# A change to a kernel

A Trainium2 kernel in raw Bass. Each change is traced through the code before it is run; then its result is given, and at the end why.

## The inputs

From the reference program:

~~~python
kernel_name = 'mk_gnn_ffn_d1_gnn_r64_a4e554'
~~~

The reference program's inputs, by name, type and shape:

~~~text
x: float32 [10000, 768]
src: int32 [5000]
dst: int32 [5000]
L0_gnn_W1: float32 [768, 768]
L0_gnn_a_src1: float32 [8, 96]
L0_gnn_a_dst1: float32 [8, 96]
L0_gnn_b1: float32 [768]
L0_gnn_W2: float32 [768, 768]
L0_gnn_a_src2: float32 [1, 768]
L0_gnn_a_dst2: float32 [1, 768]
L0_gnn_b2: float32 [768]
L0_ffn_gate_w: float32 [768, 8]
L0_ffn_w1: float32 [8, 768, 48]
L0_ffn_b1: float32 [8, 1, 48]
L0_ffn_w2: float32 [8, 48, 768]
L0_ffn_b2: float32 [8, 1, 768]
~~~

## The kernel

This version passes the check below. Parts that the changes do not touch are left out, as marked.

~~~python
from contextlib import ExitStack
import concourse.bass as bass
from concourse import mybir
ALU = mybir.AluOpType
ACT = mybir.ActivationFunctionType
AX = mybir.AxisListType
F32 = mybir.dt.float32
F32R = mybir.dt.float32r
BF16 = mybir.dt.bfloat16
I32 = mybir.dt.int32
P = 128
N, D = 10000, 768
E = 5000
KC = D // P
HEADS, HC = 8, 96
HR = P // HEADS
GE = 512
TG = GE // P
ET = -(-E // P)
EP = ET * P
EG = EP // GE
NG = -(-N // GE)
EXPERTS, HID = 8, 48
FH = EXPERTS * HID
FC = FH // P
HB = 80
HALF = D // 2
RW = D + 1
SLOPE = 0.2
# ... lines 30 to 32 left out
def wait(eng, sem, value):
    if isinstance(value, int) and value <= 0:
        return
    eng.wait_ge(sem, value)
# ... lines 37 to 42 left out
    def sb(self, name, shape, dt=F32):
        return self.ctx.enter_context(self.nc.sbuf_tensor(self.phase + name, shape, dt))
    def ps(self, name, shape=(P, 512), dt=F32):
        return self.ctx.enter_context(self.nc.psum_tensor(self.phase + name, list(shape), dt))
    def sem(self, name):
        self.made.append(self.ctx.enter_context(self.nc.semaphore(self.phase + name)))
        return self.made[-1]
# ... lines 50 to 63 left out
    s["ident"] = k.sb("ident", [P, P])
# ... lines 65 to 70 left out
    s["headmap"] = k.sb("headmap", [HEADS, P])
# ... lines 72 to 87 left out
        w2raw = k.sb("w2raw", [P, KC, D])
# ... lines 89 to 96 left out
        before = k.sb("before", [P, 2 * P])
        rows_before = k.sb("rows_before", [HB, HB])
        ones = k.sb("ones", [HB, P])
# ... lines 100 to 119 left out
        masks = k.sb("masks", [ET, 2, P])
# ... lines 121 to 127 left out
            k.sem("s_" + n) for n in ("key", "col", "w1", "av", "w2", "b", "iota", "prep", "dve", "oh", "sorted", "row",
                                      "rowst", "win", "maskst", "pn", "prod", "red", "split", "id", "vec", "hm", "edge",
                                      "onehot", "count", "node", "total", "off", "first", "run", "table", "got", "read",
                                      "last", "tri", "own")]
# ... lines 132 to 355 left out
def softmax_steps(dve, b, sem, g, np_, mask, mask_in, x_read):
    def first():
        dve.wait_ge(*mask_in)
        dve.wait_ge(sem["e_out"], g + 1)
        if sem["carry"](g):
            wait(dve, sem["z"], g)
            dve.tensor_copy(b["m"][:, 0:1], b["m"][:, GE:GE + 1])
        dve.scalar_tensor_tensor(b["e"][:], b["e"][:], SLOPE, b["e"][:], ALU.mult, ALU.max).then_inc(sem["lrelu"], 1)
        dve.wait_ge(sem["lrelu"], g + 1)
        dve.tensor_tensor_scan(b["m"][:, 1:GE + 1], mask[:, 0, :], b["e"][:], b["m"][:, 0:1],
                               ALU.min, ALU.max).then_inc(sem["m"], 1)
        dve.wait_ge(sem["m"], g + 1)
        wait(dve, *x_read)
        dve.tensor_tensor(b["x"][:, 1, :], b["e"][:], b["m"][:, 1:GE + 1], ALU.subtract)
        dve.tensor_tensor(b["x"][:, 0, :], b["m"][:, 0:GE], b["m"][:, 1:GE + 1], ALU.subtract).then_inc(sem["diff"], 1)
        dve.wait_ge(sem["diff"], g + 1)
        dve.scalar_tensor_tensor(b["x"][:, 0, :], b["x"][:, 0, :], 0.0, mask[:, 1, :], ALU.min,
                                 ALU.add).then_inc(sem["x"], 1)
    def second():
        dve.wait_ge(sem["exp"], g + 1)
        if sem["carry"](g):
            dve.tensor_copy(b["z"][:, 0:1], b["z"][:, GE:GE + 1]).then_inc(sem["zc"], 1)
            dve.wait_ge(sem["zc"], g)
        dve.tensor_tensor_scan(b["z"][:, 1:GE + 1], b["x"][:, 0, :], b["x"][:, 1, :], b["z"][:, 0:1],
                               ALU.mult, ALU.add).then_inc(sem["z"], 1)
        dve.wait_ge(sem["z"], g + 1)
        dve.tensor_tensor(b["x"][:, 0, :], b["x"][:, 0, :], b["z"][:, 0:GE], ALU.mult)
        dve.tensor_scalar(b["r"][:], b["z"][:, 1:GE + 1], 1e-16, None, ALU.add).then_inc(sem["zz"], 1)
        dve.wait_ge(sem["zz"], g + 1)
        dve.reciprocal(b["r"][:], b["r"][:]).then_inc(sem["rz"], 1)
        dve.wait_ge(sem["rz"], g + 1)
        dve.tensor_tensor(b["x"][:], b["x"][:], b["r"][:].unsqueeze(1).broadcast_to([np_, 2, GE]),
                          ALU.mult).then_inc(sem["ab"], 1)
    return first, second
def softmax_kit(k, np_):
    b = {"m": k.sb("run_max", [np_, GE + 1]), "z": k.sb("run_sum", [np_, GE + 1]), "e": k.sb("logit", [np_, GE]),
         "x": k.sb("expo", [np_, 2, GE]), "r": k.sb("rcp", [np_, GE])}
    sem = {n: k.sem("s_sm_" + n) for n in ("e_out", "lrelu", "m", "diff", "x", "exp", "zc", "z", "zz", "rz", "ab")}
    return b, sem
def gat_layer_1(nc, a, d, s):
    with ExitStack() as ctx:
        k = Kit(nc, ctx, "a_")
        xt = k.sb("xt", [P, 2, 2, KC, GE], F32R)
        xd = k.sb("xd", [P, 2, KC, 2 * P], F32R)
        raw = k.sb("raw", [P, 8, D])
        msg = k.sb("msg", [P, 2, GE])
        agg = k.sb("agg", [P, 2, GE])
# ... lines 403 to 405 left out
        rows = k.sb("rows", [P, 2, TG, P])
        ab = k.sb("ab", [P, 2, 2, GE])
        carry = k.sb("carry", [P, KC])
        mask = k.sb("mask", [HEADS, 2, 2, GE])
        b, sem = softmax_kit(k, HEADS)
# ... lines 411 to 422 left out
        T = [k.ps("p_t0"), k.ps("p_t1")]
        H = [k.ps("p_h0"), k.ps("p_h1")]
        LG, EX, AS, RO = k.ps("p_lg"), k.ps("p_ex"), k.ps("p_as"), k.ps("p_ro")
        raw_in, st, mask_in = k.sems("s_raw", 8), k.sems("s_st", 2), k.sems("s_mask", 2)
# ... lines 427 to 429 left out
            k.sem("s_" + n) for n in ("pos_ready", "passed_p", "passed_v", "pos_in", "staged", "stat", "mvr", "vv",
                                      "pw", "ln", "normed", "turned", "hi_out", "lo_out", "dlog", "lg_done",
                                      "ab_ex", "ab_out", "h_done", "msg_done", "agg_done", "car", "neg_done",
                                      "elu_done", "g_done", "tail_done", "rows_out", "as_done", "as_out", "st_as",
                                      "dflt", "init")]
        sem["carry"] = lambda g: not (isinstance(g, int) and g == 0)
# ... lines 436 to 445 left out
        def _(pool):
# ... lines 447 to 452 left out
            def gather(G, u):
                for j in (2 * u, 2 * u + 1):
                    q = 8 * G + j
                    wait(pool, turned, 2 * q - 14)
                    pool.tensor_copy(stage[:, j:j + 1], s["gidx"][:, bass.ds(q, 1)]).then_inc(staged, 1)
                    carried_wait(pool, passed_p, staged, q + 1)
                    pool.indirect_dma_start(raw[:, j, :], None, a["x"],
                                            bass.IndirectOffsetOnAxis(ap=stage[:, j:j + 1], axis=0)).then_inc(raw_in[j], 16)
                    pool.indirect_dma_start(pstage[:, j:j + 1], None, d["node_pos"],
                                            bass.IndirectOffsetOnAxis(ap=stage[:, j:j + 1], axis=0)).then_inc(pos_in, 16)
# ... lines 463 to 515 left out
                wait(sp, sem["ab"], g - 1)
# ... lines 517 to 554 left out
        def _(act):
            def normalise(G, u):
                r = 4 * G + u
                act.wait_ge(ln, r + 1)
                for n in range(2):
                    act.activation(raw[:, 2 * u + n, :], raw[:, 2 * u + n, :], ACT.Identity,
                                   bias=nmr[:, u % 2, n:n + 1], scale=rstd[:, u % 2, n:n + 1]).then_inc(normed, 1)
            def high(G, W, j):
                q = 8 * G + j
                if j in (0, 1):
                    wait(act, dlog, 2 * G)
                elif j in (2, 3):
                    act.wait_ge(dlog, 2 * G + 1)
                else:
                    wait(act, h_done, 6 * G - 6)
                for h in range(2):
                    act.wait_ge(turned, 2 * q + h + 1)
                    if j < 4:
                        out = xd[:, 0, 3 * h:3 * h + 3, (j % 2) * P:(j % 2 + 1) * P]
                    else:
                        out = xt[:, W, 0, 3 * h:3 * h + 3, (j - 4) * P:(j - 3) * P]
                    act.activation(out, T[h][:, 0:3 * P].rearrange("p (k j) -> p k j", k=3), ACT.Copy).then_inc(hi_out, 1)
            def logit_copy(G):
                act.wait_ge(lg_done, G + 1)
                wait(act, sem["ab"], G)
                act.activation(b["e"][:], LG[0:HEADS, :], ACT.Copy).then_inc(sem["e_out"], 1)
# ... lines 581 to 583 left out
            def ab_copy(g, w):
                wait(act, agg_done, 6 * g - 6)
                act.wait_ge(ab_ex, 2 * g + 1)
                act.activation(ab[:, w, 0, :], EX[:], ACT.Copy).then_inc(ab_out, 1)
                act.wait_ge(ab_ex, 2 * g + 2)
                act.activation(ab[:, w, 1, :], LG[:], ACT.Copy).then_inc(ab_out, 1)
# ... lines 590 to 654 left out
        def _(dve):
# ... lines 656 to 668 left out
            def low(G, W, j):
                q = 8 * G + j
                for h in range(2):
                    dve.wait_ge(hi_out, 2 * q + h + 1)
                    if j < 4:
                        v = xd[:, :, 3 * h:3 * h + 3, (j % 2) * P:(j % 2 + 1) * P]
                    else:
                        v = xt[:, W, :, 3 * h:3 * h + 3, (j - 4) * P:(j - 3) * P]
                    dve.tensor_tensor(v[:, 1], T[h][:, 0:3 * P].rearrange("p (k j) -> p k j", k=3), v[:, 0].bitcast(F32),
                                      ALU.subtract).then_inc(lo_out, 1)
            def scan_chunk(g, w, m):
                c = 6 * g + m
                if m == 0:
                    dve.wait_ge(ab_out, 2 * g + 2)
                dve.wait_ge(h_done, c + 1)
                dve.tensor_tensor(msg[:, m % 2, :], H[m % 2][:], ab[:, w, 1, :], ALU.mult).then_inc(msg_done, 1)
                wait(dve, elu_done, c - 1)
                wait(dve, pos_ready, c - 1)
                dve.wait_ge(msg_done, c + 1)
                dve.tensor_tensor_scan(agg[:, m % 2, :], ab[:, w, 0, :], msg[:, m % 2, :], carry[:, m:m + 1],
                                       ALU.mult, ALU.add).then_inc(agg_done, 1)
                dve.wait_ge(agg_done, c + 1)
                dve.tensor_copy(carry[:, m:m + 1], agg[:, m % 2, GE - 1:GE]).then_inc(car, 1)
                wait(dve, g_done, c - 1)
                dve.tensor_scalar(pos_part[:, m % 2, :], agg[:, m % 2, :], bm1[:, m:m + 1], -1.0, ALU.add,
                                  ALU.max).then_inc(pos_ready, 1)
            def softmax(G, W, loaded):
                return softmax_steps(dve, b, sem, G, HEADS, mask[:, W, :, :], (mask_in[W], loaded), (ab_ex, 2 * G))
            dve.wait_ge(init, 1)
            dve.tensor_scalar(bm1[:], s["b1col"][:], -1.0, None, ALU.add)
            dve.tensor_scalar(bdef[:, 1, :], s["b1col"][:], 0.0, None, ALU.min).then_inc(dflt, 1)
            dve.wait_ge(dflt, 2)
            dve.scalar_tensor_tensor(bdef[:, 0, :], bdef[:, 1, :], -1.0, bdef[:, 0, :], ALU.add, ALU.add).then_inc(dflt, 1)
            moments(0, 0)
            for u in range(4):
                if u < 3:
                    moments(0, u + 1)
                low(0, 0, 2 * u)
                low(0, 0, 2 * u + 1)
            first_, second_ = softmax(0, 0, 16)
            moments(1, 0)
            first_()
            moments(1, 1)
            second_()
            def body(g, w, nxt, chain):
                for m in range(6):
                    if nxt and 1 <= m <= 4:
                        low(g + 1, 1 - w, 2 * m - 1)
                    if nxt and m == 0:
                        low(g + 1, 1 - w, 0)
                    if nxt and m < 2:
                        moments(g + 1, m + 2)
                    if chain and m == 4:
                        moments(g + 2, 0)
                        moments(g + 2, 1)
                    if nxt and m == 4:
                        first_, second_ = softmax(g + 1, 1 - w, 8 * g + (24 if w else 16))
                        first_()
                    if nxt and 1 <= m < 4:
                        low(g + 1, 1 - w, 2 * m)
                    scan_chunk(g, w, m)
                    if nxt and m == 4:
                        second_()
            groups(dve, body)
        @block.tensor
        def _(pe):
            def turn(G, j):
                q = 8 * G + j
                pe.wait_ge(normed, q + 1)
                for h in range(2):
                    wait(pe, lo_out, 2 * q + h - 1)
                    for kk in range(3):
                        mm = pe.transpose(T[h][:, kk * P:(kk + 1) * P],
                                          raw[:, j, (3 * h + kk) * P:(3 * h + kk + 1) * P], s["ident"][:])
                    mm.then_inc(turned, 1)
            def passes(out, lhs, rhs, start, stop, lint=False):
                for i, (x, y) in enumerate(((0, 0), (1, 0), (0, 1))):
                    mm = pe.matmul(out, lhs(x), rhs(y), start=start and i == 0, stop=stop and i == 2, skip_group_check=lint)
                return mm
            def dst_logits(G, hh):
                pe.wait_ge(lo_out, 16 * G + 4 * hh + 4)
                if hh == 0:
                    wait(pe, ab_out, 2 * G)
                for kk in range(KC):
                    mm = passes(LG[0:HEADS, hh * 2 * P:(hh + 1) * 2 * P], lambda i: s["v1"][:, 1, i, kk, :],
                                lambda i: xd[:, i, kk, :], hh == 0 and kk == 0, False, True)
                mm.then_inc(dlog, 1)
            def src_logits(G, W):
                pe.wait_ge(lo_out, 16 * G + 16)
                for kk in range(KC):
                    mm = passes(LG[0:HEADS, :], lambda i: s["v1"][:, 0, i, kk, :], lambda i: xt[:, W, i, kk, :],
                                False, kk == KC - 1, True)
                mm.then_inc(lg_done, 1)
            def spread(g):
                pe.wait_ge(sem["ab"], g + 1)
                pe.matmul(EX[:], s["headmap"][:], b["x"][:, 0, :], start=True, stop=True).then_inc(ab_ex, 1)
                pe.matmul(LG[:], s["headmap"][:], b["x"][:, 1, :], start=True, stop=True).then_inc(ab_ex, 1)
            def products(g, w, m, part):
                c = 6 * g + m
                if part == 0:
                    wait(pe, msg_done, c - 1)
                for kk in (range(0, 3), range(3, KC))[part]:
                    mm = passes(H[m % 2][:], lambda i: s["w1s"][:, i, kk, m * P:(m + 1) * P],
                                lambda i: xt[:, w, i, kk, :], kk == 0, kk == KC - 1, True)
                if part == 1:
                    mm.then_inc(h_done, 1)
            def tail(g, m):
# ... lines 776 to 780 left out
                for t in range(TG):
                    mm = pe.matmul(AS[:, 2 * t:2 * t + 2], g1[:, m % 2, t * P:(t + 1) * P], s["v2"][:, m, :], start=(m == 0 and t == 0),
                                   stop=(m == 5), skip_group_check=True)
                if m == 5:
                    mm.then_inc(as_done, 1)
                for t in range(TG):
                    mm = pe.transpose(RO[:, t * P:(t + 1) * P], g1[:, m % 2, t * P:(t + 1) * P], s["ident"][:])
                mm.then_inc(tail_done, 1)
            pe.wait_ge(dflt, 3)
            for m in range(KC):
                mm = pe.matmul(AS[0:1, 0:2], bdef[:, 0, m:m + 1], s["v2"][:, m, :], start=(m == 0), stop=(m == KC - 1))
            mm.then_inc(dflt, 1)
            pe.wait_ge(dflt, 5)
            for j in range(8):
                turn(0, j)
                if j in (1, 3):
                    dst_logits(0, j // 2)
            src_logits(0, 0)
            def body(g, w, nxt, chain):
                for m in range(6):
                    products(g, w, m, 0)
                    if nxt and m in (1, 2):
                        dst_logits(g + 1, m - 1)
                    if nxt and m < 4:
                        turn(g + 1, 2 * m)
                    if nxt and m == 4:
                        src_logits(g + 1, 1 - w)
                    products(g, w, m, 1)
                    if m == 0:
                        spread(g)
                    if m >= 2:
                        tail(g, m - 2)
                    elif not (isinstance(g, int) and g == 0):
                        tail(g - 1, m + 4)
                    if nxt and m < 4:
                        turn(g + 1, 2 * m + 1)
            groups(pe, body)
            tail(EG - 1, 4)
            tail(EG - 1, 5)
def gat_layer_2(nc, a, d, s):
    with ExitStack() as ctx:
        k = Kit(nc, ctx, "b_")
# ... lines 823 to 836 stand in the diff
        w2s = k.sb("w2s", [P, 2, KC, D], F32R)
        weights = k.sb("weights", [P, KC, D])
        w1raw = weights[:, 0:FC, :].rearrange("p m n -> p (m n)").rearrange("p (k h u) -> p k h u", h=EXPERTS, u=HID)
        w2raw = weights[:, FC:2 * FC, :]
        T = [k.ps("p_t0"), k.ps("p_t1")]
# ... lines 842 to 851 stand in the diff
            with eng.Fori(0, (EG - 4) // 2) as i:
                body(2 * i + 1, 1, True, True)
                body(2 * i + 2, 0, True, True)
            body(EG - 3, (EG - 3) % 2, True, True)
            body(EG - 2, EG % 2, True, False)
# ... lines 857 to 865 stand in the diff
                carried_wait(pool, passed_p, staged, g + 1)
                for j in range(TG):
                    pool.indirect_dma_start(dlog[:, w, j:j + 1], None, d["dst_logit"],
# ... lines 869 to 915 stand in the diff
                             a["L0_gnn_W2"][h * HC:(h + 1) * HC, :].rearrange("(m r) n -> r m n", r=HR)).then_inc(w2_in, 16)
            mask_load(1, 1)
            sp.dma_start(bias[:], a["L0_gnn_b2"].partition_broadcast(P)).then_inc(bias_in, 16)
            sp.dma_start(d["layer2"][EP, :], a["L0_gnn_b2"]).then_inc(dflt, 16)
            sp.wait_ge(w2_lo, 1)
            for h in range(EXPERTS):
                sp.dma_start(w1raw[:, :, h, :], a["L0_ffn_w1"][h].rearrange("(k p) u -> p k u", p=P)).then_inc(ffn_in, 16)
                sp.dma_start(w2raw[h * HR:(h + 1) * HR, :, :],
                             a["L0_ffn_w2"][h].rearrange("(m r) n -> r m n", r=HR)).then_inc(ffn_in, 16)
            def body(g, w, nxt, chain):
# ... lines 926 to 932 stand in the diff
                sp.wait_ge(st[w], 16 * 2 * EG)
# ... lines 934 to 986 stand in the diff
                        act.activation(s["f1"][:, 0, kk, :].rearrange("p (m h r) -> p m h r", h=EXPERTS, r=HR),
                                       w1raw[:, kk, :, :].rearrange("p h (m r) -> p m h r", r=HR), ACT.Copy)
                    act.activation(s["f2"][:, 0, :, :], w2raw, ACT.Copy).then_inc(ffn_hi, 1)
            groups(act, body)
        @block.vector
        def _(dve):
# ... lines 993 to 1077 stand in the diff
                                       w2s[:, y, kk, h * HALF:(h + 1) * HALF], start=kk == 0 and i == 0,
# ... lines 1079 to 1102 stand in the diff
        k = Kit(nc, ctx, "f_")
        xt = k.sb("xt", [P, 2, 2, KC, GE], F32R)
        x1 = k.sb("x1", [P, 2, TG, D])
        raw = k.sb("raw", [P, TG, D])
        res = k.sb("res", [P, TG, D])
        hid = k.sb("hid", [P, FC, GE])
        hs = k.sb("hs", [P, 2, FC, GE], F32R)
        stage = k.sb("stage", [P, 2, TG], I32)
        stats = k.sb("stats", [P, 2, 2, 2, 6])
        mv = k.sb("mv", [P, 2, 2, 2])
        rstd = k.sb("rstd", [P, 2, 2])
        nmr = k.sb("nmr", [P, 2, 2])
        ln_const = k.sb("ln_const", [P, 6])
        b1 = k.sb("b1", [P, FC])
        graw = k.sb("graw", [P, KC, EXPERTS])
        gate = k.sb("gate", [P, KC, 2, EXPERTS], F32R)
        sel = k.sb("sel", [2 * EXPERTS, EXPERTS])
        b2raw = k.sb("b2raw", [96, D])
        b2s = k.sb("b2s", [96, D], F32R)
        spread_f = k.sb("spread_f", [96, P])
        spread_w = k.sb("spread_w", [96, P], F32R)
        cpad = k.sb("cpad", [P, TG, 96])
        ct = k.sb("ct", [96, GE], F32R)
        lg16 = k.sb("lg16", [2 * EXPERTS, GE])
        lg = k.sb("lg", [P, TG, EXPERTS])
        top = k.sb("top", [P, TG, 8])
        top_i = k.sb("top_i", [P, TG, 8], mybir.dt.uint32)
        top_f = k.sb("top_f", [P, TG, 2])
        iota_i = k.sb("iota_i", [P, EXPERTS], I32)
        iota_f = k.sb("iota_f", [P, EXPERTS])
        gap = k.sb("gap", [P, TG])
        wgt = k.sb("wgt", [P, 2, TG])
        onehot = k.sb("onehot", [P, 2, TG, EXPERTS])
        comb = k.sb("comb", [P, TG, EXPERTS])
        comb_hi = k.sb("comb_hi", [P, TG, EXPERTS], F32R)
        T = [k.ps("p_t0"), k.ps("p_t1")]
        H = [k.ps("p_h0"), k.ps("p_h1")]
        R = k.ps("p_r")
        ROW = [k.ps(f"p_row{i}") for i in range(3)]
        raw_in, st = k.sems("s_raw", TG), k.sems("s_st", TG)
        x_in = [k.sems(f"s_x{w}_", TG) for w in range(2)]
        (passed_p, passed_v, staged, init, added, stat, mvr, vv, pw, ln, normed, turned, hi_out, lo_out, router_done, lg16_out,
         sums_done, dv, gap_done, tanh_done, comb_done, ct_done, ct_out, ce_done, h_done, gelu_done, scaled, hhi, hlo,
         unit_done, row_out, small_in, consts) = [
            k.sem("s_" + n) for n in ("passed_p", "passed_v", "staged", "init", "added", "stat", "mvr", "vv", "pw", "ln", "normed", "turned",
                                      "hi", "lo", "router", "lg16", "sums", "dv", "gap", "tanh", "comb", "ct", "ct_out",
                                      "ce", "h", "gelu", "scaled", "hhi", "hlo", "unit", "row", "small", "consts")]
# ... lines 1150 to 1157 left out
        def rows_of(g, t):
            if isinstance(g, int) and g == NG - 1:
                return bass.ds(N - GE + t * P, P)
            return bass.ds(g * GE + t * P, P)
        @block.sync
        def _(sp):
# ... lines 1164 to 1174 left out
            for n in (0, 2):
                sp.dma_start(spread_f[32 * n:32 * n + EXPERTS, :], s["headmap"][:]).then_inc(small_in, 16)
            for t in range(TG):
                load(1, 1, t)
            def body(g, w, more):
                if isinstance(g, int) and g == NG - 1:
                    for t in range(TG):
                        sp.wait_ge(st[t], 16 * (NG - 1))
                for t in range(TG):
                    sp.wait_ge(row_out, 8 * g + 2 * t + 2)
                    if more:
                        load(g + 2, w, t)
                    sp.dma_start(out[rows_of(g, t), :], res[:, t, :]).then_inc(st[t], 16)
# ... lines 1188 to 1192 left out
            for t in range(TG):
                sp.wait_ge(st[t], 16 * NG)
        @block.gpsimd
        def _(pool):
# ... lines 1197 to 1204 left out
            pool.affine_select(out=sel[:], in_=sel[:], compare_op=ALU.not_equal, fill=1.0, base=0,
                               pattern=[[-1, EXPERTS]], channel_multiplier=1).then_inc(init, 1)
            pool.wait_ge(init, 1)
            pool.affine_select(out=sel[:], in_=sel[:], compare_op=ALU.not_equal, fill=1.0, base=-EXPERTS,
                               pattern=[[-1, EXPERTS]], channel_multiplier=1).then_inc(init, 1)
            def group(G, W):
                wait(pool, ln, 2 * G)
                pool.tensor_copy(stage[:, W, :], s["pnode"][:, bass.ds(TG * G, TG)]).then_inc(staged, 1)
                def gather(tiles):
                    for t in tiles:
                        wait(pool, turned, 8 * G - 8 + 2 * t + 2)
                        carried_wait(pool, passed_p, staged, G + 1)
                        pool.indirect_dma_start(raw[:, t, :], None, d["layer2"],
                                                bass.IndirectOffsetOnAxis(ap=stage[:, W, t:t + 1], axis=0)).then_inc(raw_in[t], 16)
                start = isinstance(G, int) and G == 0
                gather(range(TG))
                for u in range(2):
                    r = 2 * G + u
                    for t in (2 * u, 2 * u + 1):
# ... lines 1224 to 1227 left out
                        pool.tensor_tensor(x1[:, W, t, :], x1[:, W, t, :], raw[:, t, :], ALU.add).then_inc(added, 1)
                    pool.wait_ge(mvr, r + 1)
                    pool.tensor_tensor(rstd[:, u, :], mv[:, u, :, 1], ln_const[:, 2:4], ALU.add)
                    pool.tensor_tensor(nmr[:, u, :], mv[:, u, :, 0], ln_const[:, 4:6], ALU.mult).then_inc(vv, 1)
# ... lines 1232 to 1234 left out
                    pool.tensor_tensor(nmr[:, u, :], nmr[:, u, :], rstd[:, u, :], ALU.mult).then_inc(ln, 1)
# ... lines 1236 to 1241 left out
        def _(act):
            def normalise(G, W, t):
                act.wait_ge(ln, 2 * G + t // 2 + 1)
                act.activation(raw[:, t, :], x1[:, W, t, :], ACT.Identity, bias=nmr[:, t // 2, t % 2:t % 2 + 1],
                               scale=rstd[:, t // 2, t % 2:t % 2 + 1]).then_inc(normed, 1)
            def high(G, W, h):
                act.wait_ge(turned, 8 * G + h + 1)
                wait(act, h_done, 3 * G - 3)
                act.activation(xt[:, W, 0, 3 * (h % 2):3 * (h % 2) + 3, (h // 2) * P:(h // 2 + 1) * P],
                               T[h % 2][:, 0:3 * P].rearrange("p (k j) -> p k j", k=3), ACT.Copy).then_inc(hi_out, 1)
# ... lines 1252 to 1305 left out
        def _(dve):
            def moments(G, W, u):
                r = 2 * G + u
                wait(dve, normed, 4 * G - 4 + 2 * u + 2)
                for n in range(2):
# ... lines 1311 to 1316 left out
                    for h in range(2):
                        ins = dve.bn_stats(stats[:, u, n, h, :], x1[:, W, t, h * HALF:(h + 1) * HALF])
# ... lines 1319 to 1322 left out
            def low(G, W, h):
                dve.wait_ge(hi_out, 8 * G + h + 1)
                v = xt[:, W, :, 3 * (h % 2):3 * (h % 2) + 3, (h // 2) * P:(h // 2 + 1) * P]
                dve.tensor_tensor(v[:, 1], T[h % 2][:, 0:3 * P].rearrange("p (k j) -> p k j", k=3), v[:, 0].bitcast(F32),
                                  ALU.subtract).then_inc(lo_out, 1)
            DV = 8
            def best_two(g):
# ... lines 1330 to 1337 left out
                for t in range(TG):
                    ins = dve.max(top[:, t, :], lg[:, t, :])
                step(ins)
                dve.tensor_tensor(gap[:], top[:, :, 0], top[:, :, 1], ALU.subtract).then_inc(gap_done, 1)
                for t in range(TG):
                    ins = dve.max_index(top_i[:, t, :], top[:, t, :], lg[:, t, :])
                step(ins)
                step(dve.tensor_copy(top_f[:], top_i[:, :, 0:2]))
                for j in range(2):
                    ins = dve.tensor_tensor(onehot[:, j, :, :], iota_f[:].unsqueeze(1).broadcast_to([P, TG, EXPERTS]),
# ... lines 1348 to 1365 left out
            def scale(g, m):
# ... lines 1367 to 1372 left out
            def residual(g, w, u):
# ... lines 1374 to 1377 left out
                cols = slice(h * HALF, (h + 1) * HALF)
# ... lines 1379 to 1416 left out
        def _(pe):
            def turn(G, h):
                t = h // 2
                pe.wait_ge(normed, 4 * G + t + 1)
                wait(pe, lo_out, 8 * G + h - 1)
                for kk in range(3):
                    mm = pe.transpose(T[h % 2][:, kk * P:(kk + 1) * P],
                                      raw[:, t, (3 * (h % 2) + kk) * P:(3 * (h % 2) + kk + 1) * P], s["ident"][:])
                mm.then_inc(turned, 1)
            def router(G, W):
                pe.wait_ge(lo_out, 8 * G + 8)
                wait(pe, scaled, 3 * G)
                for kk in range(KC):
                    pe.matmul(R[0:2 * EXPERTS, :], gate[:, kk, :, :].rearrange("p n e -> p (n e)"), xt[:, W, 0, kk, :],
                              start=kk == 0, stop=False, skip_group_check=True)
                    mm = pe.matmul(R[0:EXPERTS, :], gate[:, kk, 0, :], xt[:, W, 1, kk, :], start=False,
                                   stop=kk == KC - 1, skip_group_check=True)
                mm.then_inc(router_done, 1)
            def sums(g):
                pe.wait_ge(lg16_out, g + 1)
                for t in range(TG):
                    mm = pe.matmul(R[:, t * EXPERTS:(t + 1) * EXPERTS], lg16[:, t * P:(t + 1) * P], sel[:],
                                   start=True, stop=True, skip_group_check=True)
                mm.then_inc(sums_done, 1)
            def weights_turn(g):
                pe.wait_ge(comb_done, 3 * g + 3)
                for t in range(TG):
                    mm = pe.transpose(R[0:96, t * P:(t + 1) * P], cpad[:, t, :], s["ident"][:])
# ... lines 1445 to 1448 left out
            def hidden(g, w, m, part):
                if part == 0:
                    wait(pe, gelu_done, 3 * g + m - 1)
                for kk in (range(0, 3), range(3, KC))[part]:
                    for i, (x, y) in enumerate(((0, 0), (1, 0), (0, 1))):
                        mm = pe.matmul(H[(w + m) % 2][:], s["f1"][:, x, kk, m * P:(m + 1) * P], xt[:, w, y, kk, :],
# ... lines 1455 to 1457 left out
            def unit(g, u, chunks):
                t, h = u // 2, u % 2
                cols = slice(h * HALF, (h + 1) * HALF)
# ... lines 1461 to 1464 left out
                for m in chunks:
                    if u == 0:
                        pe.wait_ge(hlo, 3 * g + m + 1)
                    for i, (x, y) in enumerate(((0, 0), (1, 0), (0, 1))):
                        mm = pe.matmul(ROW[u % 3][:, 0:HALF], hs[:, x, m, t * P:(t + 1) * P], s["f2"][:, y, m, cols],
# ... lines 1470 to 1501 left out
def build(nc, *arrays):
# ... lines 1503 to 1505 left out
    d = {
        "sorted_dst": nc.dram_tensor("sorted_dst", (EP + 2, 1), F32, kind="Internal").ap(),
        "masks": nc.dram_tensor("edge_masks", (2, EP), F32, kind="Internal").ap(),
        "node_pos": nc.dram_tensor("node_pos", (HB * P, 1), I32, kind="Internal").ap(),
        "layer1": nc.dram_tensor("layer1", (EP + 1, RW), F32, kind="Internal").ap(),
        "dst_logit": nc.dram_tensor("dst_logit", (EP + 1, 1), F32, kind="Internal").ap(),
        "layer2": nc.dram_tensor("layer2", (EP + 1, D), F32, kind="Internal").ap(),
# ... lines 1513 to 1540 left out
~~~

## The check

Each version is built for the chip and then run in the instruction-level simulator with its race detector on. The run must end, and the outputs must be finite and agree with the reference within bounds. A version can fail by a data race, a semaphore race, a deadlock, NaN or inf, wrong values, a read of memory that it has not written, or a refusal by the build. The simulator fills memory that was never written with NaN and refuses most reads of bytes that still belong to an earlier tile.

## Change 1, to the kernel above

~~~diff
--- before.py
+++ after.py
@@ -823,14 +823,17 @@
         xt = k.sb("xt", [P, 2, 2, KC, GE], F32R)
         raw = k.sb("raw", [P, 2, TG, RW])
         dlog = k.sb("dlog", [P, 2, TG])
-        lcol = k.sb("lcol", [P, 2, TG, HEADS])
-        msg = k.sb("msg", [P, 2, GE])
-        agg = k.sb("agg", [P, 2, GE])
-        ab = k.sb("ab", [P, 2, GE])
-        carry = k.sb("carry", [P, KC])
-        mask = k.sb("mask", [HEADS, 2, 2, GE])
-        b, sem = softmax_kit(k, HEADS)
-        sem["carry"] = lambda g: not (isinstance(g, int) and g == 0)
+        lsum = k.sb("lsum", [P, TG])
+        lcol = k.sb("lcol", [P, 2, TG])
+        agg = k.sb("agg", [P, KC, GE])
+        decay = k.sb("decay", [P, 2, GE])
+        mask = k.sb("mask", [1, 2, GE])
+        run_max = k.sb("run_max", [1, GE + 1])
+        run_sum = k.sb("run_sum", [1, GE + 1])
+        expo = k.sb("expo", [1, 2, GE])
+        ones = k.sb("ones", [1, P])
+        cols = k.sb("cols", [P, 2, 2, TG])
+        rz = k.sb("rz", [P, 2, TG])
         stage = k.sb("stage", [P, 2, 8], I32)
         bias = k.sb("bias", [P, D])
         rows = k.sb("rows", [P, 2, D])
@@ -842,10 +845,12 @@
         LG, EX = k.ps("p_lg"), k.ps("p_ex")
         ROW = [k.ps(f"p_row{i}") for i in range(4)]
         raw_in, st, mask_in = k.sems("s_raw", 2), k.sems("s_st", 2), k.sems("s_mask", 2)
-        (passed_p, staged, init, lcol_done, lg_done, ab_ex, ab_out, turned, msg_done, agg_done, car, hi_out, lo_out, lo_p,
-         unit_done, unit_out, row_out, bias_in, dflt, ffn_in, ffn_hi, ffn_lo, w2_in, w2_hi, w2_lo) = [
-            k.sem("s_" + n) for n in ("passed_p", "staged", "init", "lcol", "lg", "ab_ex", "ab_out", "turned", "msg", "agg",
-                                      "car", "hi", "lo", "lo_p", "unit", "unit_out", "row", "bias", "dflt", "ffn_in", "ffn_hi", "ffn_lo", "w2_in", "w2_hi", "w2_lo")]
+        (passed_p, staged, init, lsum_done, lcol_done, lg_done, mc, m_done, diff, shifted, exp_done, z_done, zc, back_done, cols_out,
+         rz_done, ex_done, decay_out, weighted, turned, agg_done, hi_out, lo_out, unit_done, row_out, bias_in, dflt, ffn_in,
+         ffn_hi, ffn_lo, w2_in, w2_hi, w2_lo) = [
+            k.sem("s_" + n) for n in ("passed_p", "staged", "init", "lsum", "lcol", "lg", "mc", "m", "diff", "shifted", "exp", "z",
+                                      "zc", "back", "cols", "rz", "ex", "decay", "weighted", "turned", "agg", "hi", "lo", "unit",
+                                      "row", "bias", "dflt", "ffn_in", "ffn_hi", "ffn_lo", "w2_in", "w2_hi", "w2_lo")]
         block = k.block()
         def groups(eng, body):
             body(0, 0, True, True)
@@ -857,9 +862,10 @@
             body(EG - 1, (EG - 1) % 2, False, False)
         @block.gpsimd
         def _(pool):
-            pool.memset(b["m"][:, 0:1], 0.0)
-            pool.memset(b["z"][:, 0:1], 0.0)
-            pool.memset(carry[:], 0.0).then_inc(init, 1)
+            pool.memset(run_max[:, 0:1], 0.0)
+            pool.memset(run_sum[:, 0:1], 0.0)
+            pool.memset(ones[:], 1.0)
+            pool.memset(agg[:, :, GE - 1:GE], 0.0).then_inc(init, 1)
             def gather(g, w):
                 wait(pool, turned, 6 * g - 6)
                 pool.tensor_copy(stage[:, w, :], s["pos"][:, bass.ds(8 * g, 8)]).then_inc(staged, 1)
@@ -869,47 +875,30 @@
                                             bass.IndirectOffsetOnAxis(ap=stage[:, w, j:j + 1], axis=0)).then_inc(raw_in[w], 16)
                     pool.indirect_dma_start(raw[:, w, j, :], None, d["layer1"],
                                             bass.IndirectOffsetOnAxis(ap=stage[:, w, 4 + j:5 + j], axis=0)).then_inc(raw_in[w], 16)
-            def add_bias(g, tiles):
-                for t in tiles:
-                    pool.wait_ge(unit_out, 8 * g + 2 * t + 2)
-                    pool.tensor_tensor(rows[:, t % 2, :], rows[:, t % 2, :], bias[:], ALU.add).then_inc(row_out, 1)
             gather(0, 0)
             gather(1, 1)
             pool.wait_ge(w2_hi, 1)
             pool.tensor_tensor(w2s[:, 1, :, :], weights[:], w2s[:, 0, :, :].bitcast(F32), ALU.subtract).then_inc(w2_lo, 1)
-            def low(G, W, kk):
-                pool.wait_ge(hi_out, 6 * G + kk + 1)
-                pool.tensor_tensor(xt[:, W, 1, kk, :], agg[:, kk % 2, :], xt[:, W, 0, kk, :].bitcast(F32),
-                                   ALU.subtract).then_inc(lo_p, 1)
+            gather(2, 0)
             def body(g, w, nxt, chain):
-                if nxt:
-                    low(g + 1, 1 - w, 0)
-                    low(g + 1, 1 - w, 1)
-                add_bias(g, [0])
-                if nxt:
-                    low(g + 1, 1 - w, 2)
-                add_bias(g, [1])
                 if not isinstance(g, int) or g < EG - 3:
                     gather(g + 3, 1 - w)
-                add_bias(g, [2, 3])
-                if isinstance(g, int) and g == EG - 2:
+                if isinstance(g, int) and g == 0:
                     pool.wait_ge(ffn_hi, 1)
                     for kk in range(KC):
                         pool.tensor_tensor(s["f1"][:, 1, kk, :].rearrange("p (m h r) -> p m h r", h=EXPERTS, r=HR),
                                            w1raw[:, kk, :, :].rearrange("p h (m r) -> p m h r", r=HR),
                                            s["f1"][:, 0, kk, :].bitcast(F32).rearrange("p (m h r) -> p m h r", h=EXPERTS, r=HR),
                                            ALU.subtract)
-                    pool.tensor_tensor(s["f2"][:, 1, :, :], w2raw, s["f2"][:, 0, :, :].bitcast(F32), ALU.subtract).then_inc(ffn_lo, 1)
-            for kk in range(3):
-                low(0, 0, kk)
-            gather(2, 0)
-            pool.wait_ge(bias_in, 16)
+                    for m in range(FC):
+                        ins = pool.tensor_tensor(s["f2"][:, 1, m, :], w2raw[:, m, :], s["f2"][:, 0, m, :].bitcast(F32), ALU.subtract)
+                    ins.then_inc(ffn_lo, 1)
             groups(pool, body)
         @block.sync
         def _(sp):
             def mask_load(g, w):
-                wait(sp, sem["ab"], g - 1)
-                sp.dma_start(mask[:, w, :, :], d["masks"][:, bass.ds(g * GE, GE)].partition_broadcast(HEADS)).then_inc(mask_in[w], 16)
+                wait(sp, shifted, g - 1)
+                sp.dma_start(mask[:, w, :], d["masks"][0:1, bass.ds(g * GE, GE)]).then_inc(mask_in[w], 16)
             mask_load(0, 0)
             for h in range(HEADS):
                 sp.dma_start(weights[h * HR:(h + 1) * HR, :, :],
@@ -926,7 +915,7 @@
                 if chain:
                     mask_load(g + 2, w)
                 for t in range(TG):
-                    sp.wait_ge(row_out, 4 * g + t + 1)
+                    sp.wait_ge(row_out, 8 * g + 2 * t + 2)
                     sp.dma_start(d["layer2"][bass.ds(g * GE + t * P, P), :], rows[:, t % 2, :]).then_inc(st[t % 2], 16)
             groups(sp, body)
             for w in range(2):
@@ -934,53 +923,41 @@
             sp.wait_ge(dflt, 16)
         @block.scalar
         def _(act):
-            def logit_copy(G):
-                act.wait_ge(lg_done, G + 1)
-                wait(act, sem["ab"], G)
-                act.activation(b["e"][:], LG[0:HEADS, :], ACT.Copy).then_inc(sem["e_out"], 1)
             def exps(G):
-                act.wait_ge(sem["x"], G + 1)
-                act.activation(b["x"][:], b["x"][:], ACT.Exp).then_inc(sem["exp"], 1)
-            def ab_copy(G):
-                wait(act, agg_done, 6 * G)
-                act.wait_ge(ab_ex, 2 * G + 2)
-                act.activation(ab[:, 0, :], EX[:], ACT.Copy)
-                act.activation(ab[:, 1, :], LG[:], ACT.Copy).then_inc(ab_out, 1)
-            def unit_copy(g, u):
-                t, h = u // 2, u % 2
-                act.wait_ge(unit_done, 8 * g + u + 1)
-                if h == 0:
-                    wait(act, st[t % 2], 16 * (2 * g + t // 2))
-                act.activation(rows[:, t % 2, h * HALF:(h + 1) * HALF], ROW[u % 4][:, 0:HALF], ACT.Copy).then_inc(unit_out, 1)
+                act.wait_ge(shifted, G + 1)
+                act.activation(expo[:], expo[:], ACT.Exp).then_inc(exp_done, 1)
+            def decay_copy(G, W):
+                wait(act, agg_done, 6 * G - 6)
+                act.wait_ge(ex_done, G + 1)
+                act.activation(decay[:, W, :], EX[:], ACT.Copy).then_inc(decay_out, 1)
+            def weigh(G, W):
+                act.wait_ge(cols_out, G + 1)
+                for t in range(TG):
+                    act.activation(raw[:, W, t, 0:D], raw[:, W, t, 0:D], ACT.Copy, scale=cols[:, W, 0, t:t + 1]).then_inc(weighted, 1)
             def high(G, W, kk):
                 act.wait_ge(agg_done, 6 * G + kk + 1)
                 wait(act, unit_done, 8 * G - 8)
-                act.activation(xt[:, W, 0, kk, :], agg[:, kk % 2, :], ACT.Copy).then_inc(hi_out, 1)
+                act.activation(xt[:, W, 0, kk, :], agg[:, kk, :], ACT.Copy).then_inc(hi_out, 1)
             act.wait_ge(w2_in, 16 * HEADS)
             act.activation(w2s[:, 0, :, :], weights[:], ACT.Copy).then_inc(w2_hi, 1)
-            logit_copy(0)
             exps(0)
-            ab_copy(0)
+            weigh(0, 0)
+            decay_copy(0, 0)
             for kk in range(KC):
                 high(0, 0, kk)
                 if kk == 1:
-                    logit_copy(1)
-                if kk == 2:
                     exps(1)
-            ab_copy(1)
+            weigh(1, 1)
+            decay_copy(1, 1)
             def body(g, w, nxt, chain):
                 for u in range(8):
-                    if u >= 1:
-                        unit_copy(g, u - 1)
-                    if nxt and u < KC:
-                        high(g + 1, 1 - w, u)
-                    if chain and u == 2:
-                        logit_copy(g + 2)
-                    if chain and u == 3:
+                    if nxt and 1 <= u <= KC:
+                        high(g + 1, 1 - w, u - 1)
+                    if chain and u == 4:
                         exps(g + 2)
-                unit_copy(g, 7)
-                if chain:
-                    ab_copy(g + 2)
+                    if chain and u == 7:
+                        decay_copy(g + 2, w)
+                        weigh(g + 2, w)
                 if isinstance(g, int) and g == 0:
                     act.wait_ge(ffn_in, 16 * 2 * EXPERTS)
                     for kk in range(KC):
@@ -993,85 +970,134 @@
             def logit_columns(G, W):
                 dve.wait_ge(raw_in[W], 64 * (G - W) + 128)
                 wait(dve, lg_done, G - 1)
-                dve.tensor_tensor(lcol[:, W, :, :], raw[:, W, :, D:D + 1].broadcast_to([P, TG, HEADS]),
-                                  dlog[:, W, :].unsqueeze(2).broadcast_to([P, TG, HEADS]), ALU.add).then_inc(lcol_done, 1)
-            def scan_chunk(G, kk):
+                dve.tensor_tensor(lsum[:], raw[:, W, :, D], dlog[:, W, :], ALU.add).then_inc(lsum_done, 1)
+                dve.wait_ge(lsum_done, G + 1)
+                dve.scalar_tensor_tensor(lcol[:, W, :], lsum[:], SLOPE, lsum[:], ALU.mult, ALU.max).then_inc(lcol_done, 1)
+            def softmax_max(G, W):
+                dve.wait_ge(mask_in[W], 8 * (G - W) + 16)
+                dve.wait_ge(lg_done, G + 1)
+                if not (isinstance(G, int) and G == 0):
+                    dve.wait_ge(z_done, G)
+                    dve.tensor_copy(run_max[:, 0:1], run_max[:, GE:GE + 1]).then_inc(mc, 1)
+                    dve.wait_ge(mc, G)
+                dve.tensor_tensor_scan(run_max[:, 1:GE + 1], mask[:, W, :], LG[0:1, :], run_max[:, 0:1],
+                                       ALU.min, ALU.max).then_inc(m_done, 1)
+                dve.wait_ge(m_done, G + 1)
+                wait(dve, back_done, G)
+                wait(dve, ex_done, G)
+                dve.tensor_tensor(expo[:, 1, :], LG[0:1, :], run_max[:, 1:GE + 1], ALU.subtract)
+                dve.tensor_tensor(expo[:, 0, :], run_max[:, 0:GE], run_max[:, 1:GE + 1], ALU.subtract).then_inc(diff, 1)
+                dve.wait_ge(diff, G + 1)
+                dve.tensor_tensor(expo[:, 0, :], expo[:, 0, :], mask[:, W, :], ALU.min).then_inc(shifted, 1)
+            def softmax_sum(G):
+                dve.wait_ge(exp_done, G + 1)
+                if not (isinstance(G, int) and G == 0):
+                    dve.tensor_copy(run_sum[:, 0:1], run_sum[:, GE:GE + 1]).then_inc(zc, 1)
+                    dve.wait_ge(zc, G)
+                dve.tensor_tensor_scan(run_sum[:, 1:GE + 1], expo[:, 0, :], expo[:, 1, :], run_sum[:, 0:1],
+                                       ALU.mult, ALU.add).then_inc(z_done, 1)
+            def columns(G, W):
+                dve.wait_ge(back_done, G + 1)
+                wait(dve, weighted, 4 * G - 4)
+                wait(dve, rz_done, 2 * G - 2)
+                dve.tensor_copy(cols[:, W, :, :], LG[:, 0:2 * TG].rearrange("p (n t) -> p n t", n=2)).then_inc(cols_out, 1)
+            def reciprocals(G, W):
+                dve.wait_ge(cols_out, G + 1)
+                wait(dve, row_out, 8 * G - 8)
+                dve.tensor_scalar(rz[:, W, :], cols[:, W, 1, :], 1e-16, None, ALU.add).then_inc(rz_done, 1)
+                dve.wait_ge(rz_done, 2 * G + 1)
+                dve.reciprocal(rz[:, W, :], rz[:, W, :]).then_inc(rz_done, 1)
+            def scan_chunk(G, W, kk):
                 c = 6 * G + kk
                 if kk == 0:
-                    dve.wait_ge(ab_out, G + 1)
+                    dve.wait_ge(decay_out, G + 1)
                 dve.wait_ge(turned, c + 1)
-                dve.tensor_tensor(msg[:, kk % 2, :], T[kk % 2][:], ab[:, 1, :], ALU.mult).then_inc(msg_done, 1)
-                wait(dve, hi_out, c - 1)
-                if kk in (0, 1, 5):
-                    wait(dve, lo_out, 3 * G + (kk - 1 if kk < 3 else 1))
-                else:
-                    dve.wait_ge(lo_p, 3 * G + kk - 1)
-                dve.wait_ge(msg_done, c + 1)
-                dve.tensor_tensor_scan(agg[:, kk % 2, :], ab[:, 0, :], msg[:, kk % 2, :], carry[:, kk:kk + 1],
+                wait(dve, hi_out, c - 5)
+                wait(dve, lo_out, c - 5)
+                wait(dve, agg_done, c - 5)
+                dve.tensor_tensor_scan(agg[:, kk, :], decay[:, W, :], T[kk % 2][:], agg[:, kk, GE - 1:GE],
                                        ALU.mult, ALU.add).then_inc(agg_done, 1)
-                dve.wait_ge(agg_done, c + 1)
-                dve.tensor_copy(carry[:, kk:kk + 1], agg[:, kk % 2, GE - 1:GE]).then_inc(car, 1)
             def low(G, W, kk):
-                if kk < 3:
-                    return
                 dve.wait_ge(hi_out, 6 * G + kk + 1)
-                dve.tensor_tensor(xt[:, W, 1, kk, :], agg[:, kk % 2, :], xt[:, W, 0, kk, :].bitcast(F32),
+                dve.tensor_tensor(xt[:, W, 1, kk, :], agg[:, kk, :], xt[:, W, 0, kk, :].bitcast(F32),
                                   ALU.subtract).then_inc(lo_out, 1)
-            def softmax(G, W):
-                return softmax_steps(dve, b, sem, G, HEADS, mask[:, W, :, :], (mask_in[W], 8 * (G - W) + 16), (ab_ex, 2 * G))
+            def unit_rows(g, w, u):
+                t, h = u // 2, u % 2
+                dve.wait_ge(unit_done, 8 * g + u + 1)
+                if u == 0:
+                    dve.wait_ge(rz_done, 2 * g + 2)
+                if h == 0:
+                    wait(dve, st[t % 2], 16 * (2 * g + t // 2))
+                half = slice(h * HALF, (h + 1) * HALF)
+                dve.scalar_tensor_tensor(rows[:, t % 2, half], ROW[u % 4][:, 0:HALF], rz[:, w, t:t + 1], bias[:, half],
+                                         ALU.mult, ALU.add).then_inc(row_out, 1)
             dve.wait_ge(init, 1)
             logit_columns(0, 0)
-            first_, second_ = softmax(0, 0)
-            first_()
-            second_()
+            softmax_max(0, 0)
+            softmax_sum(0)
+            columns(0, 0)
+            reciprocals(0, 0)
             logit_columns(1, 1)
-            first_, second_ = softmax(1, 1)
             for kk in range(KC):
-                scan_chunk(0, kk)
-                low(0, 0, kk)
-                if kk == 1:
-                    first_()
-            second_()
+                scan_chunk(0, 0, kk)
+                if kk == 0:
+                    softmax_max(1, 1)
+                if kk >= 1:
+                    low(0, 0, kk - 1)
+            low(0, 0, KC - 1)
+            softmax_sum(1)
+            columns(1, 1)
+            reciprocals(1, 1)
+            dve.wait_ge(bias_in, 16)
             def body(g, w, nxt, chain):
+                if chain:
+                    logit_columns(g + 2, w)
                 for u in range(8):
+                    if nxt and 2 <= u <= KC + 1:
+                        low(g + 1, 1 - w, u - 2)
                     if nxt and 1 <= u <= KC:
-                        low(g + 1, 1 - w, u - 1)
-                    if nxt and u < KC:
-                        scan_chunk(g + 1, u)
+                        scan_chunk(g + 1, 1 - w, u - 1)
+                    unit_rows(g, w, u)
                     if chain:
-                        if u == 0:
-                            logit_columns(g + 2, w)
                         if u == 2:
-                            first_, second_ = softmax(g + 2, w)
-                            first_()
+                            softmax_max(g + 2, w)
                         if u == 4:
-                            second_()
+                            softmax_sum(g + 2)
+                        if u == 6:
+                            columns(g + 2, w)
+                        if u == 7:
+                            reciprocals(g + 2, w)
             groups(dve, body)
         @block.tensor
         def _(pe):
             def logits(G, W):
                 pe.wait_ge(lcol_done, G + 1)
-                wait(pe, ab_out, G)
+                wait(pe, cols_out, G)
                 for t in range(TG):
-                    mm = pe.transpose(LG[0:HEADS, t * P:(t + 1) * P], lcol[:, W, t, :], s["ident"][:])
+                    mm = pe.transpose(LG[0:1, t * P:(t + 1) * P], lcol[:, W, t:t + 1], s["ident"][:])
                 mm.then_inc(lg_done, 1)
-            def spread(G):
-                pe.wait_ge(sem["ab"], G + 1)
-                pe.matmul(EX[:], s["headmap"][:], b["x"][:, 0, :], start=True, stop=True).then_inc(ab_ex, 1)
-                pe.matmul(LG[:], s["headmap"][:], b["x"][:, 1, :], start=True, stop=True).then_inc(ab_ex, 1)
+            def back(G):
+                pe.wait_ge(z_done, G + 1)
+                wait(pe, decay_out, G)
+                pe.matmul(EX[:], ones[:], expo[:, 0, :], start=True, stop=True).then_inc(ex_done, 1)
+                for t in range(TG):
+                    pe.transpose(LG[:, t:t + 1], expo[:, 1, t * P:(t + 1) * P], s["ident"][0:1, 0:1])
+                for t in range(TG):
+                    mm = pe.transpose(LG[:, TG + t:TG + t + 1], run_sum[:, 1 + t * P:1 + (t + 1) * P], s["ident"][0:1, 0:1])
+                mm.then_inc(back_done, 1)
             def turn(G, W, kk):
-                wait(pe, msg_done, 6 * G + kk - 1)
+                pe.wait_ge(weighted, 4 * G + 4)
+                wait(pe, agg_done, 6 * G + kk - 1)
                 for t in range(TG):
                     mm = pe.transpose(T[kk % 2][:, t * P:(t + 1) * P], raw[:, W, t, kk * P:(kk + 1) * P], s["ident"][:])
                 mm.then_inc(turned, 1)
             def unit(g, w, u):
                 t, h = u // 2, u % 2
                 if u == 0:
-                    pe.wait_ge(lo_out, 3 * g + 3)
-                    pe.wait_ge(lo_p, 3 * g + 3)
+                    pe.wait_ge(lo_out, 6 * g + 6)
                     if isinstance(g, int) and g == 0:
                         pe.wait_ge(w2_lo, 1)
-                wait(pe, unit_out, 8 * g + u - 3)
+                wait(pe, row_out, 8 * g + u - 3)
                 for kk in range(KC):
                     for i, (x, y) in enumerate(((0, 0), (1, 0), (0, 1))):
                         mm = pe.matmul(ROW[u % 4][:, 0:HALF], xt[:, w, x, kk, t * P:(t + 1) * P],
@@ -1079,24 +1105,21 @@
                                        stop=kk == KC - 1 and i == 2)
                 mm.then_inc(unit_done, 1)
             logits(0, 0)
-            spread(0)
+            back(0)
             for kk in range(KC):
                 turn(0, 0, kk)
                 if kk == 0:
                     logits(1, 1)
+            back(1)
             def body(g, w, nxt, chain):
-                if nxt:
-                    turn(g + 1, 1 - w, 0)
                 for u in range(8):
                     unit(g, w, u)
-                    if isinstance(g, int) and g == 0 and u == 0:
-                        spread(1)
-                    if nxt and u < KC - 1:
-                        turn(g + 1, 1 - w, u + 1)
+                    if nxt and u < KC:
+                        turn(g + 1, 1 - w, u)
                     if chain and u == 1:
                         logits(g + 2, w)
-                if chain:
-                    spread(g + 2)
+                    if chain and u == 5:
+                        back(g + 2)
             groups(pe, body)
 def moe_ffn(nc, a, d, s, out):
     with ExitStack() as ctx:
~~~

### Trace

1. The diff, hunk by hunk.
- Buffers: `lcol` shrinks. `msg`, `ab`, `carry` and the softmax kit go. `agg` becomes [P, KC, GE]. New are `lsum`, `decay`, `run_max`, `run_sum`, `expo`, `ones`, `cols` and `rz`, and `mask` is one partition.
- Semaphores: a new list in place of the old.
- Pool: four memsets, no `low`, no bias add; the FFN split moves to g == 0.
- SP: `mask_load` loads row 0 only; the store waits for `row_out` at 8g+2t+2.
- Act: `decay_copy` and `weigh` replace `ab_copy`; `unit_copy` goes.
- DVE: softmax on one partition, `columns`, `reciprocals`, scans straight from T, `unit_rows`.
- PE: `logits` to one row, `back` instead of `spread`, new order.

2. Space and names. Removed per partition: 256+4096+4096+4096+24+8192+12296 = 33056 B. Added: 16+32+12288+4096+4096+2052+2052+4096+512+64+32 = 29332 B. It shrinks. The tuple has 33 targets and the list 33 names, in the same order. PSUM stays T 2, LG, EX, ROW 4 = 8 banks.

3. Algebra. The old form normalised at every edge; the new one runs agg = exp(m_prev-m)·agg + exp(e-m)·h and divides by `run_sum` + 1e-16 in `unit_rows`. These are equal. Is dropping mask row 1 right? Row 0 feeds `ALU.min, ALU.max` in the scan. For that scan to work it must be far below every logit at a segment start and above every maximum elsewhere. So `min(diff, mask)` gives a huge negative at a start (exp is 0) and diff, already ≤ 0, elsewhere. The lines that fill the masks are left out, but the unchanged scan in `softmax_steps` needs those values. LeakyReLU before the transpose is the same function. All heads previously held the same logit, so `ones` replaces `headmap` soundly.

4. First values. `run_max[:, 0:1]`, `run_sum[:, 0:1]`, `ones` and `agg[:, :, GE - 1:GE]` are memset, with `init` on the last. DVE waits for `init` 1; PE reads `ones` after `z_done`, which follows DVE. `scan_chunk` takes its initial from `agg[:, kk, GE-1:GE]`, which it also overwrites. Is the carry safe? The initial is needed at the first element and that byte is written at the last. The previous scan of the chunk is c-6, and `wait(dve, agg_done, c - 5)` covers it. For c = 6, hi, lo and agg must each be 1: high, low and scan of (0,0). Closed.

5. LG. `logits(G)` waits `cols_out` G, so `columns(G-1)` has read LG. `softmax_max(G)` waits `lg_done` G+1; its two LG reads precede `z_done`, which `back(G)` waits for at G+1. `columns(G)` waits `back_done` G+1. No two engines are on the bank together. EX: `back` waits `decay_out` G. T: `turn` waits `agg_done` 6G+kk-1, that is scan c-2. ROW: `unit` waits `row_out` 8g+u-3, the reader of u-4.

6. The one-partition buffers. `expo` is rewritten after `back_done` G and `ex_done` G. `run_sum` is rewritten in `softmax_sum(G)`, which comes after the `back_done` wait of `softmax_max(G)` in DVE order, so PE's transposes of it are over. `run_max` head copy: after `z_done` G, then `mc` G is waited. Same-engine read-after-write, which the Trainium skill's VectorE page says the DRAIN does not cover: `lsum_done`, `mc`, `m_done`, `diff`, `zc`, `cols_out` and `rz_done` 2G+1 each stand between the pair. Could `lsum` be overwritten under its reader? `logit_columns(G)` follows `softmax_max(G-1)`, whose `lg_done` G wait implies `lcol_done` G.

7. Two-slot buffers. `decay`: 6G-6 is the last scan of G-2. `cols`: `weighted` 4G-4 and `rz_done` 2G-2 are the counts after G-2. `rz`: `row_out` 8G-8. `mask`: `shifted` G-1, and `mask_in[W]` 8(G-W)+16 gives 16, 32 for G = 0, 2. `raw`: the gather waits `turned` 6G-6, all turns of G-2, and those follow weighing and the D column read. `xt`: `unit_done` 8G-8. `rows`: `st[t % 2]` at 16(2g+t//2); for g=0, t=2 that is 16, one store.

8. Operands. Each DVE instruction has at most one PSUM tensor: LG, T or ROW. `back` transposes [1,128] with `ident[0:1,0:1]` into [128,1], fp32, so no paired-slot rule applies. `logits` transposes [128,1] into [1,128]. `ones` [1,128] against [1,512] gives the full EX bank. Nothing accumulates in LG. Act takes a [P,1] scale on Copy; the ScalarE page gives scale as an immediate or per-partition pointer. Whether the builder limits Copy is not printed.

9. Prologue order. DVE: softmax 0 needs `logits(0)`, `exps(0)`, `back(0)`; apart from Act's `w2_in` wait ahead of `exps(0)`, each needs only earlier DVE signals. `scan_chunk(0,0,0)` needs `decay_out` 1, after `weigh(0,0)` and `ex_done` 1. `softmax_max(1)` needs `lg_done` 2; PE issues `logits(1)` after turn 0, with `cols_out` 1. Act does `exps(1)` after high 1, and `low(0,0,1)` needs `hi_out` 2 only. `back(1)` comes after all turns and needs `z_done` 2, issued after low 5. No cycle.

10. Body 0. DVE `logit_columns(2)` needs `raw_in[0]` 256: `gather(2,0)` needs `turned` 6, reached. PE u=2 `turn(1,2)` needs `agg_done` 7, DVE's scan at u=1, which needs `turned` 7 from PE u=0. DVE u=4 `softmax_sum(2)` needs `exps(2)`, after high(1,3), `agg_done` 10, the scan just issued at u=4, whose `turned` 10 is from PE u=3. PE u=5 `back(2)` needs that `z_done` 3 and `decay_out` 2. DVE u=5 unit_rows needs `unit_done` 6, issued before `back(2)`. DVE u=6 `columns(2)` needs `back_done` 3. `reciprocals(2)` at u=7 needs `row_out` 8, issued just before. Act u=7 then follows. Closed.

11. FFN split at g == 0. Pool waits `ffn_hi` after `gather(3,1)`. Act reaches it after group 2, whose rows are already gathered, and `ffn_in` needs only `w2_lo` first. Is `weights` still wanted by layer 2? Both w2s halves are finished at `w2_lo` 1. Pool then does gather(4) in body 1. No cycle.

12. Middle and end. g = 4 shifts every engine count by whole groups: 6, 8, 4, 2 and 1, matching increments per group. Gathers run g+3 = 3..9. Body 7 prepares group 9, body 8 scans and splits it (`lo_out` 60), and body 9 only multiplies. Its last `row_out` is 80 = 8·9+2·3+2. `st` reaches 16·2·EG on each slot.

13. Weighing. No fault was found. The riskiest new access is the scan that reads and overwrites its own carry in `agg`, closed by `wait(dve, agg_done, c - 5)`; next is the shared LG bank, closed by `wait(pe, cols_out, G)`. What is left is the builder's view of the one-element transposes and the Copy scale. The forecast is a pass.

Verdict before the run: it passes the check (chance of passing: 85 in 100).

### Result

The version passed the check. It also gave the right result on a Trainium2 chip.

## Why change 1 passed

A near version failed with a data race:

~~~text
RaceCondition: Single-core race (core 0)
READ(b_run_max) without proper synchronization with prior op WRITE(b_run_max) which is DVE instruction #917, but this READ is only synchronized with DVE instructions through #915.
Prior Instruction I-6979 : DVE TensorCopy wait:S[b_s_z]>=1 out=[dt.float32@b_run_max_set:[[513, 1], [1, 1]]] in=[dt.float32@b_run_max_set+512:[[513, 1], [1, 1]]] 
[cut]
~~~

From that version to this one (the hunks that bear on the fault; 6 others are left out):

~~~diff
--- before.py
+++ after.py
@@ -846,8 +846,8 @@
         ROW = [k.ps(f"p_row{i}") for i in range(4)]
         raw_in, st, mask_in = k.sems("s_raw", 2), k.sems("s_st", 2), k.sems("s_mask", 2)
-        (passed_p, staged, init, lsum_done, lcol_done, lg_done, m_done, diff, shifted, exp_done, z_done, zc, back_done, cols_out,
+        (passed_p, staged, init, lsum_done, lcol_done, lg_done, mc, m_done, diff, shifted, exp_done, z_done, zc, back_done, cols_out,
          rz_done, ex_done, decay_out, weighted, turned, agg_done, hi_out, lo_out, unit_done, row_out, bias_in, dflt, ffn_in,
          ffn_hi, ffn_lo, w2_in, w2_hi, w2_lo) = [
-            k.sem("s_" + n) for n in ("passed_p", "staged", "init", "lsum", "lcol", "lg", "m", "diff", "shifted", "exp", "z",
+            k.sem("s_" + n) for n in ("passed_p", "staged", "init", "lsum", "lcol", "lg", "mc", "m", "diff", "shifted", "exp", "z",
                                       "zc", "back", "cols", "rz", "ex", "decay", "weighted", "turned", "agg", "hi", "lo", "unit",
                                       "row", "bias", "dflt", "ffn_in", "ffn_hi", "ffn_lo", "w2_in", "w2_hi", "w2_lo")]
@@ -979,5 +979,6 @@
                 if not (isinstance(G, int) and G == 0):
                     dve.wait_ge(z_done, G)
-                    dve.tensor_copy(run_max[:, 0:1], run_max[:, GE:GE + 1])
+                    dve.tensor_copy(run_max[:, 0:1], run_max[:, GE:GE + 1]).then_inc(mc, 1)
+                    dve.wait_ge(mc, G)
                 dve.tensor_tensor_scan(run_max[:, 1:GE + 1], mask[:, W, :], LG[0:1, :], run_max[:, 0:1],
                                        ALU.min, ALU.max).then_inc(m_done, 1)
~~~

The delicate place is the carried maximum. In `softmax_max`, for each group after the first, `tensor_copy(run_max[:, 0:1], run_max[:, GE:GE + 1])` writes the column that the next scan takes as its initial value. Both instructions are on DVE. The near version had nothing between them, and its race names exactly that copy: the write of `b_run_max`, DVE #917, waiting on `b_s_z` at 1, so G = 1. The reader is synchronised only through #915. The message is cut before the reader; likely it is the `tensor_tensor_scan` that follows.

The deciding rule stands in the message and in the Trainium skill's VectorE page: the DRAIN does not make a same-engine read-after-write safe. This version adds `.then_inc(mc, 1)` and `dve.wait_ge(mc, G)`. The copy is skipped at G = 0, so after group G's copy `mc` is G, and the wait is exact. The `run_sum` copy has the same guard through `zc`.

The rest holds by similar counts. The `agg` carry is read by the scan that overwrites it, after `wait(dve, agg_done, c - 5)`. LG passes from `columns(G-1)` to `logits(G)` by `cols_out`, and from `softmax_max(G)` to `back(G)` through `z_done`.

The trace in hindsight. The forecast was right. Step 6 decided it: it names `mc` among the waits that stand between a DVE write and its DVE read, which is the pair the near version left open. Step 13 ranked the `agg` carry and LG as riskier and did not single out this copy. Step 2 is false in one figure: "= 29332 B"; its own terms add to 29336. The space still shrinks. Step 3 rested on left-out lines for the mask values, and step 13 left the one-element transposes and the Copy `scale` open; the pass and the right result on the chip settle those.

To carry over. When a Vector-engine softmax is rewritten with a carried column, check that a wait that covers the copy into that column, or an explicit drain, stands between it and the next scan, and, where the wait counts the copy's own increments, that the count allows for the skipped first group.
